# A change to a kernel

A Trainium2 kernel in raw Bass. Each change is traced through the code before it is run; then its result is given, and at the end why.

## The inputs

The reference program's inputs, by name, type and shape:

~~~text
L0_attn_x: float32 [4, 2048, 512]
L0_attn_ln_g: float32 [512]
L0_attn_ln_b: float32 [512]
L0_attn_W_qkv: float32 [512, 1536]
L0_attn_b_qkv: float32 [1536]
L0_attn_W_gate: float32 [512, 512]
L0_attn_b_gate: float32 [512]
L0_attn_W_proj: float32 [512, 512]
L0_attn_b_proj: float32 [512]
L0_ffn_U1: float32 [512, 128]
L0_ffn_V1: float32 [128, 2048]
L0_ffn_b1: float32 [2048]
L0_ffn_U2: float32 [2048, 128]
L0_ffn_V2: float32 [128, 512]
L0_ffn_b2: float32 [512]
~~~

## The kernel

This version passes the check below. Parts that the changes do not touch are left out, as marked.

~~~python
import concourse.bass as bass
from concourse import mybir
from contextlib import ExitStack
F32 = mybir.dt.float32
F32R = mybir.dt.float32r
ALU = mybir.AluOpType
ACT = mybir.ActivationFunctionType
AX = mybir.AxisListType
P = 128
BATCHES = 4
SEQ = 2048
DM = 512
HEAD = 32
DFF = 2048
RANK = 128
KT = DM // P
HPG = P // HEAD
FT = DFF // P
PAIRS = FT // 2
CHUNKS = BATCHES * SEQ // P
POSITIONS = SEQ // P
GROUP = 2 * P
GROUPS = CHUNKS // 2
EPS = 1e-5
NH = DM // HEAD
class Chunk:
    def __init__(self, p, off):
        self.p, self.off = p, off
        self.slot = off % 4
        self.half = off % 2
        m = 4 * p + off if isinstance(p, int) else None
        self.exists = m is None or 0 <= m < CHUNKS
        self.first = m is not None and m < BATCHES
        self.row = (p + off // 4) * P
    def done(self, per=1, i=1):
        return self.p * (4 * per) + (per * self.off + i)
    def dmas(self):
        return self.p * 16 + 16 * (self.off // 4 + 1)
class Group:
    def __init__(self, p, off):
        self.p, self.off = p, off
        g = 2 * p + off if isinstance(p, int) else None
        self.exists = g is None or 0 <= g < GROUPS
    def done(self, per=1, i=1):
        return self.p * (2 * per) + (per * self.off + i)
    def chunk(self, a):
        return Chunk(self.p, 2 * self.off + a)
def wait(eng, sem, value):
    if isinstance(value, int) and value <= 0:
        return
    eng.wait_ge(sem, value)
def steps(eng, step):
    for p in (0, 1):
        for b in range(4):
            step(p, b)
    with eng.Fori(2, POSITIONS - 1) as p:
        for b in range(4):
            step(p, b)
    for p in (POSITIONS - 1, POSITIONS):
        for b in range(4):
            step(p, b)
def block_kernel(nc, x, ln_g, ln_b, w_qkv, b_qkv, w_gate, b_gate, w_proj, b_proj,
                 u1, v1, b1, u2, v2, b2, out, carry_dram):
    ctx = ExitStack()
    with ctx:
        def sb(name, shape, dt=F32):
            return ctx.enter_context(nc.sbuf_tensor(name, shape, dt))
        def sb_over(name, over, shape, dt):
            with nc.sbuf_tensor(name, shape, F32) as first:
                pass
            return first, sb(over, shape, dt)
        def sem(name):
            return ctx.enter_context(nc.semaphore(name))
# ... lines 74 to 79 left out
        GATE, KEY, QUERY, VALUE = range(4)
# ... lines 81 to 83 left out
        cols = sb("cols", [P, FT + 2 * KT])
        b1_cols, g_cols, lnb_cols = cols[:, 0:FT], cols[:, FT:FT + KT], cols[:, FT + KT:FT + 2 * KT]
# ... lines 86 to 90 left out
        x1s = sb("x1s", [P, 4, DM])
# ... lines 92 to 118 left out
        h_full, h_lo = sb_over("h_full", "h_lo", [P, 2, 2 * GROUP], F32R)
        lnb_wide = probs[:, 0, :].rearrange("p (k n) -> p k n", k=KT)
        def bank(name):
            return ctx.enter_context(nc.psum_tensor(name, [P, DM], F32))
        ps_a = bank("ps_a")
        ps_b = bank("ps_b")
        ps_t = bank("ps_t")
        ps_c = bank("ps_c")
        ps_d = bank("ps_d")
        ps_h = [bank("ps_h0"), bank("ps_h1")]
        ps_q = bank("ps_q")
        names = """vectors_turned cols_ready stage_hi stage_lo stage_bias bias_done consts_pool state_zero query_zero
            biases vectors wide bias_ready
            x_stats x_small z_ready xb_ready tz_done zt_hi_ready zt_ready
            gate_done gate_evac gate_sig gate_scale_ready
            key_done key_steps key_ready key_hi_ready key_lo_ready
            query_done query_steps query_ready value_done value_ready
            sums_done den_steps tk_done key_t_hi_ready key_t_ready tq_done query_t_ready
            query_bd_hi_ready query_bd_ready
            scores_done probs_ready state_done state_ready ot_done ot_hi_ready ot_ready
            y_done x1_steps x1_small z1_ready x1b_ready tx_done x1t_hi_ready x1t_ready
            p_done pt_hi_ready pt_ready h_done h_full_ready h_hi_ready h_lo_ready
            qacc_done qt_hi_ready qt_ready result_done result_ready carry_in""".split()
        s = {n: sem(n) for n in names}
        x_in = [sem(f"x_in{i}") for i in range(4)]
        stored = [sem(f"stored{i}") for i in range(4)]
        carry_out = [sem(f"carry_out{i}") for i in range(4)]
        stage_in = [sem(f"stage_in{i}") for i in range(4)]
        wq_v = w_qkv.rearrange("(k p) n -> k p n", p=P)
        wg_v = w_gate.rearrange("(k p) n -> k p n", p=P)
        tiles = [(wg_v[k, :, :], wx_hi[:, k, GATE, :], wx_lo[:, k, GATE, :], None, None) for k in range(KT)]
        for group, third in ((KEY, 1), (QUERY, 0), (VALUE, 2)):
            tiles += [(wq_v[k, :, third * DM:(third + 1) * DM], wx_hi[:, k, group, :],
                       wx_lo[:, k, group, :], k, group) for k in range(KT)]
# ... lines 153 to 160 left out
                          v1_lo[:, four, :].rearrange(flat), None, None))
        for i in range(FT // 4):
            four = slice(4 * i, 4 * i + 4)
            tiles.append((u2[i * DM:(i + 1) * DM, :].rearrange("(k p) n -> p k n", p=P),
                          u2_hi[:, four, :].rearrange(flat), u2_lo[:, four, :].rearrange(flat), None, None))
        tiles.append((v2, v2_hi[:, :], v2_lo[:, :], None, None))
        with_bias = [t for t, tile in enumerate(tiles) if tile[4] is not None]
        bias_order = [KEY, QUERY, VALUE]
        block = ctx.enter_context(nc.Block())
        @block.sync
        def _(sp):
            def load_x(c):
                if not c.exists:
                    return
                wait(sp, s["x1_steps"], Chunk(c.p, c.off - 4).done(3, 1))
                sp.dma_start(xs[:, c.slot, :], x[c.slot, bass.ds(c.row, P), :]).then_inc(x_in[c.slot], 16)
            def store(c):
                sp.wait_ge(s["result_ready"], c.done())
                sp.dma_start(out[c.slot, bass.ds(c.row, P), :], x1s[:, c.slot, :]).then_inc(stored[c.slot], 16)
            at = 0
            for v, k in ((b1, FT), (ln_g, KT), (ln_b, KT)):
                sp.dma_start(vector_rows[at:at + k, :], v.rearrange("(k p) -> k p", p=P))\
                    .then_inc(s["vectors"], 16)
                at += k
            for t, (src, _, _, _, _) in enumerate(tiles):
                slot = x1s[:, t % 4, :]
                if t >= 4:
                    sp.wait_ge(s["stage_lo"], t - 3)
                    used = sum(w <= t - 4 for w in with_bias)
                    if used:
                        sp.wait_ge(s["stage_bias"], used)
                dst = slot if len(src.shape) == 2 else slot.rearrange("p (k n) -> p k n", k=src.shape[1])
                sp.dma_start(dst, src).then_inc(stage_in[t % 4], 16)
                if t < 3:
                    load_x(Chunk(0, t))
            def step(p, b):
                if b % 2:
                    g = Group(p, (b - 5) // 2)
                    for a in range(2):
                        if g.exists:
                            store(g.chunk(a))
                c = Chunk(p, b)
                if c.exists:
                    sp.wait_ge(s["den_steps"], c.done(6, 2))
                    sp.dma_start(carry_dram[c.slot:c.slot + 1, :], key_sums[P - 1:P, :])\
                        .then_inc(carry_out[c.slot], 16)
                after = Chunk(p, b + 1)
                if after.exists and not after.first:
                    sp.wait_ge(carry_out[c.slot], c.dmas())
                    sp.dma_start(key_sums[:, :], carry_dram[after.slot:after.slot + 1, :].broadcast_to([P, DM]))\
                        .then_inc(s["carry_in"], 16)
                load_x(Chunk(p, b + 3))
            steps(sp, step)
            for i in range(4):
                sp.wait_ge(stored[i], 16 * POSITIONS)
                sp.wait_ge(carry_out[i], 16 * POSITIONS)
        @block.gpsimd
        def _(pool):
            E = nc.gpsimd
# ... lines 220 to 223 left out
            E.memset(probs[:, 0, :], 1.0).then_inc(s["consts_pool"], 1)
            pool.wait_ge(s["consts_pool"], 5)
            E.affine_select(out=causal_r[:, :], in_=causal, compare_op=ALU.is_ge, fill=0.0, base=0,
                            pattern=[[1, P]], channel_multiplier=-1).then_inc(s["consts_pool"], 1)
            E.affine_select(out=ident[:, :], in_=ident[:, :], compare_op=ALU.not_equal, fill=1.0, base=0,
                            pattern=[[-1, P]], channel_multiplier=1).then_inc(s["consts_pool"], 1)
            pool.wait_ge(s["cols_ready"], 1)
            for k in range(KT):
                E.tensor_scalar(lnb_wide[:, k, :], lnb_wide[:, k, :], lnb_cols[:, k:k + 1], 0.0,
                                ALU.mult, ALU.add).then_inc(s["wide"], 1)
            def tiny(out_, a, b, op, sem_):
                E.tensor_tensor(out_, a, b, op).then_inc(sem_, 1)
            def small_stats(c):
                if not c.exists:
                    return
                var, r, done = moments[:, c.slot, 1:2], small[:, c.slot, :], s["x_small"]
                pool.wait_ge(s["x_stats"], c.done(2, 2))
                wait(pool, s["value_ready"], Chunk(c.p, c.off - 4).done())
                tiny(r[:, 0:1], var, eps_col[:, :], ALU.add, done)
                pool.wait_ge(done, c.done(6, 1))
                tiny(r[:, 1:2], r[:, 0:1], minus_half[:, :], ALU.pow, done)
                pool.wait_ge(done, c.done(6, 2))
                tiny(r[:, 2:3], r[:, 1:2], r[:, 1:2], ALU.mult, done)
                pool.wait_ge(done, c.done(6, 3))
                tiny(r[:, 3:4], r[:, 2:3], var, ALU.mult, done)
                pool.wait_ge(done, c.done(6, 4))
                tiny(r[:, 5:6], r[:, 3:4], eps_col[:, :], ALU.add, done)
                pool.wait_ge(done, c.done(6, 5))
                tiny(r[:, 4:5], r[:, 5:6], minus_half[:, :], ALU.pow, done)
            def add_bias(c):
                if c.exists:
                    pool.wait_ge(s["z_ready"], c.done())
                    E.tensor_tensor(xs[:, c.slot, :], xs[:, c.slot, :], bias_proj[:, :], ALU.add)\
                        .then_inc(s["xb_ready"], 1)
            pool.wait_ge(s["consts_pool"], 7)
            small_stats(Chunk(0, 0))
            pool.wait_ge(s["biases"], 16 * 6)
            small_stats(Chunk(0, 1))
            add_bias(Chunk(0, 0))
            def h_tail(g, i):
                pool.wait_ge(s["h_hi_ready"], g.done(PAIRS, i + 1))
                E.tensor_tensor(h_lo[:, i % 2, :], h_full[:, i % 2, :], h_hi[:, i % 2, :].bitcast(F32),
                                ALU.subtract).then_inc(s["h_lo_ready"], 1)
            def step(p, b):
                n, c, d = Chunk(p, b), Chunk(p, b - 1), Chunk(p, b - 2)
                ffn = Group(p, (b - 3) // 2) if b % 2 else Group(p, (b - 4) // 2)
                pairs = range(4) if b % 2 else range(4, 8)
                if d.exists:
                    pool.wait_ge(s["z1_ready"], d.done())
                    E.tensor_tensor(x1s[:, d.slot, :], x1s[:, d.slot, :], bias_out[:, :], ALU.add)\
                        .then_inc(s["x1b_ready"], 1)
                if c.exists:
                    if c.first:
                        pool.wait_ge(s["query_zero"], 2)
                    if d.exists:
                        pool.wait_ge(s["x1b_ready"], d.done())
                    if Chunk(p, b + 1).exists:
                        pool.wait_ge(s["x_small"], Chunk(p, b + 1).done(6, 6))
                    elif n.exists:
                        pool.wait_ge(s["x1_small"], d.done(2, 2))
                    for j in range(HPG):
                        rows = slice(HEAD * j, HEAD * (j + 1))
                        pool.wait_ge(s["query_bd_hi_ready"], c.done(HPG, j + 1))
                        if j:
                            pool.wait_ge(s["query_bd_ready"], c.done(HPG, j))
                        E.tensor_tensor(query_bd_lo[rows, :, j, :], query_t[rows, :, :],
                                        query_bd_hi[rows, :, j, :].bitcast(F32), ALU.subtract)\
                            .then_inc(s["query_bd_ready"], 1)
                    pool.wait_ge(s["query_bd_ready"], c.done(HPG, HPG))
                if n.exists:
                    eps_wide = eps_col[:, :].broadcast_to([P, DM])
                    pool.wait_ge(s["key_steps"], n.done(3, 3))
                    E.tensor_tensor(keys[:, n.half, :], keys[:, n.half, :], eps_wide, ALU.add)\
                        .then_inc(s["key_ready"], 1)
                    pool.wait_ge(s["query_steps"], n.done(3, 3))
                    E.tensor_tensor(queries[:, :], queries[:, :], eps_wide, ALU.add)\
                        .then_inc(s["query_ready"], 1)
                if ffn.exists:
                    h_tail(ffn, pairs[0])
                    h_tail(ffn, pairs[1])
                add_bias(Chunk(p, b + 1))
                if n.exists:
                    pool.wait_ge(s["key_hi_ready"], n.done())
                    E.tensor_tensor(key_lo[:, :], keys[:, n.half, :], key_hi[:, :].bitcast(F32),
                                    ALU.subtract).then_inc(s["key_lo_ready"], 1)
                if ffn.exists:
                    h_tail(ffn, pairs[2])
                    h_tail(ffn, pairs[3])
                if c.exists:
                    pool.wait_ge(s["x1_steps"], c.done(3, 3))
                    wait(pool, s["z1_ready"], d.done())
                    tiny(small1[:, 0:1], moments1[:, 1:2], eps_col[:, :], ALU.add, s["x1_small"])
                    pool.wait_ge(s["x1_small"], c.done(2, 1))
                    tiny(small1[:, 1:2], small1[:, 0:1], minus_half[:, :], ALU.pow, s["x1_small"])
                small_stats(Chunk(p, b + 2))
            steps(pool, step)
        @block.scalar
        def _(act):
            E = nc.scalar
            act.dma_start(bias[:, GATE, :], b_gate.rearrange("(a n) -> a n", a=1).broadcast_to([P, DM]))\
                .then_inc(s["biases"], 16)
            b_row = b_qkv.rearrange("(a n) -> a n", a=1)
            for group, third in ((KEY, 1), (QUERY, 0), (VALUE, 2)):
                act.dma_start(bias[:, group, :], b_row[:, third * DM:(third + 1) * DM].broadcast_to([P, DM]))\
                    .then_inc(s["biases"], 16)
            act.dma_start(bias_proj[:, :], b_proj.rearrange("(a n) -> a n", a=1).broadcast_to([P, DM]))\
                .then_inc(s["biases"], 16)
            act.dma_start(bias_out[:, :], b2.rearrange("(a n) -> a n", a=1).broadcast_to([P, DM]))\
                .then_inc(s["biases"], 16)
            act.wait_ge(s["vectors_turned"], 1)
            E.activation(cols[:, :], ps_q[:, 0:FT + 2 * KT], ACT.Copy).then_inc(s["cols_ready"], 1)
            act.wait_ge(s["cols_ready"], 1)
            for t, (_, hi, _, k, _) in enumerate(tiles):
                act.wait_ge(stage_in[t % 4], 16 * (t // 4 + 1))
                scale = 1.0 if k is None else g_cols[:, k:k + 1]
                E.activation(hi, x1s[:, t % 4, :], ACT.Copy, scale=scale).then_inc(s["stage_hi"], 1)
            def z_head(c):
                if c.exists:
                    act.wait_ge(s["tz_done"], c.done())
                    E.activation(zt_hi[:, :, :].rearrange(flat), ps_t[:, :], ACT.Copy)\
                        .then_inc(s["zt_hi_ready"], 1)
            z_head(Chunk(0, 0))
            def gelu(g, i):
                act.wait_ge(s["h_done"], g.done(PAIRS, i + 1))
                for a in range(2):
                    last = E.activation(h_full[:, i % 2, a * GROUP:(a + 1) * GROUP],
                                        ps_h[i % 2][:, a * GROUP:(a + 1) * GROUP], ACT.Gelu_apprx_tanh,
                                        bias=b1_cols[:, 2 * i + a:2 * i + a + 1])
                last.then_inc(s["h_full_ready"], 1)
            def step(p, b):
                n, c, d = Chunk(p, b), Chunk(p, b - 1), Chunk(p, b - 2)
                ffn = Group(p, (b - 3) // 2) if b % 2 else Group(p, (b - 4) // 2)
                pairs = range(4) if b % 2 else range(4, 8)
                if c.exists:
                    act.wait_ge(s["tq_done"], c.done())
                    E.activation(query_t.rearrange(flat), ps_t[:, :], ACT.Copy)\
                        .then_inc(s["query_t_ready"], 1)
                if n.exists:
                    act.wait_ge(s["gate_evac"], n.done())
                    E.activation(gate[:, :], gate[:, :], ACT.Sigmoid, accum_out=gate_sum[:, :])\
                        .then_inc(s["gate_sig"], 1)
                if d.exists:
                    act.wait_ge(s["tx_done"], d.done())
                    E.activation(x1t_hi[:, :, d.half * P:(d.half + 1) * P],
                                 ps_t[:, :].rearrange("p (k n) -> p k n", k=KT), ACT.Copy)\
                        .then_inc(s["x1t_hi_ready"], 1)
                if c.exists:
                    if c.first:
                        act.wait_ge(s["query_zero"], 2)
                    act.wait_ge(s["query_t_ready"], c.done())
                    for j in range(HPG):
                        rows = slice(HEAD * j, HEAD * (j + 1))
                        E.activation(query_bd_hi[rows, :, j, :], query_t[rows, :, :], ACT.Copy)\
                            .then_inc(s["query_bd_hi_ready"], 1)
                if c.exists:
                    act.wait_ge(s["tk_done"], c.done())
                    E.activation(key_t_hi[:, :, :].rearrange(flat), ps_t[:, :], ACT.Copy)\
                        .then_inc(s["key_t_hi_ready"], 1)
                if b % 2 and ffn.exists:
                    act.wait_ge(s["p_done"], ffn.done())
                    E.activation(pt_hi[:, :], ps_c[:, 0:GROUP], ACT.Copy).then_inc(s["pt_hi_ready"], 1)
                if ffn.exists and b % 2 == 0:
                    gelu(ffn, pairs[0])
                if ffn.exists and b % 2:
                    gelu(ffn, pairs[0])
                if ffn.exists:
                    gelu(ffn, pairs[1])
                if n.exists:
                    act.wait_ge(s["key_ready"], n.done())
                    if c.exists:
                        act.wait_ge(s["scores_done"], c.done(KT, 2))
                        act.wait_ge(s["query_bd_ready"], c.done(HPG, HPG))
                    E.activation(key_hi[:, :], keys[:, n.half, :], ACT.Copy).then_inc(s["key_hi_ready"], 1)
                if ffn.exists:
                    gelu(ffn, pairs[2])
                if c.exists:
                    act.wait_ge(s["ot_done"], c.done())
                    E.activation(ot_hi[:, :, :].rearrange(flat), ps_b[:, :], ACT.Copy)\
                        .then_inc(s["ot_hi_ready"], 1)
                z_head(Chunk(p, b + 1))
                if ffn.exists:
                    gelu(ffn, pairs[3])
                    if b % 2 == 0:
                        act.wait_ge(s["qacc_done"], ffn.done())
                        E.activation(qt_hi[:, :], ps_q[:, 0:GROUP], ACT.Copy).then_inc(s["qt_hi_ready"], 1)
            steps(act, step)
        @block.vector
        def _(dve):
            E = nc.vector
            def x_stats_wait(c):
                if c.exists:
                    dve.wait_ge(x_in[c.slot], c.dmas())
                    wait(dve, s["x_small"], Chunk(c.p, c.off - 4).done(6, 6))
            def x_stats(c):
                if c.exists:
                    E.bn_stats(stats[:, c.slot, :], xs[:, c.slot, :]).then_inc(s["x_stats"], 1)
            def x_moments(c):
                if c.exists:
                    E.bn_aggr(moments[:, c.slot, :], stats[:, c.slot, :]).then_inc(s["x_stats"], 1)
            def x_norm(c):
                if c.exists:
                    dve.wait_ge(s["x_small"], c.done(6, 2))
                    before = Chunk(c.p, c.off - 3)
                    if before.exists:
                        dve.wait_ge(s["tx_done"], before.done())
                    E.tensor_scalar(zs[:, :], xs[:, c.slot, :], moments[:, c.slot, 0:1], small[:, c.slot, 1:2],
                                    ALU.subtract, ALU.mult).then_inc(s["z_ready"], 1)
            for half in (query_bd_hi, query_bd_lo):
                E.memset(half[:, :, :, :].rearrange("p k j n -> p (k j n)").bitcast(F32), 0.0)\
                    .then_inc(s["query_zero"], 1)
            E.memset(state_bd[:, :, :, :].rearrange("p b k n -> p (b k n)"), 0.0).then_inc(s["state_zero"], 1)
            for m in range(2):
                x_stats_wait(Chunk(0, m))
                x_stats(Chunk(0, m))
                dve.wait_ge(s["x_stats"], 2 * m + 1)
                x_moments(Chunk(0, m))
            x_norm(Chunk(0, 0))
            dve.wait_ge(s["cols_ready"], 1)
            for t, (_, hi, lo, k, _) in enumerate(tiles):
                dve.wait_ge(s["stage_hi"], t + 1)
                if k is None:
                    E.tensor_tensor(lo, x1s[:, t % 4, :], hi.bitcast(F32), ALU.subtract)\
                        .then_inc(s["stage_lo"], 1)
                else:
                    E.scalar_tensor_tensor(out=lo, in0=x1s[:, t % 4, :], scalar=g_cols[:, k:k + 1],
                                           in1=hi.bitcast(F32), op0=ALU.mult, op1=ALU.subtract)\
                        .then_inc(s["stage_lo"], 1)
            dve.wait_ge(s["biases"], 16 * 6)
            for i, group in enumerate(bias_order):
                dve.wait_ge(s["bias_done"], i + 1)
                ps = (ps_b, ps_c, ps_d)[i]
                E.tensor_tensor(bias[:, group, :], ps[:, :], bias[:, group, :], ALU.add)\
                    .then_inc(s["bias_ready"], 1)
            dve.wait_ge(s["bias_ready"], 3)
            def z_tail(c):
                if c.exists:
                    dve.wait_ge(s["zt_hi_ready"], c.done())
                    E.tensor_tensor(zt_lo[:, :, :].rearrange(flat), ps_t[:, :],
                                    zt_hi[:, :, :].rearrange(flat).bitcast(F32), ALU.subtract)\
                        .then_inc(s["zt_ready"], 1)
            z_tail(Chunk(0, 0))
            def squared_relu(n, done, chain, ps, group, dst, between=lambda: None):
                dve.wait_ge(done, n.done())
                E.scalar_tensor_tensor(out=dst, in0=ps[:, :], scalar=small[:, n.slot, 4:5],
                                       in1=bias[:, group, :], op0=ALU.mult, op1=ALU.add).then_inc(chain, 1)
                dve.wait_ge(chain, n.done(3, 1))
                E.scalar_tensor_tensor(out=dst, in0=dst, scalar=gate_scale[:, 1:2], in1=gate[:, :],
                                       op0=ALU.mult, op1=ALU.mult).then_inc(chain, 1)
                between()
                dve.wait_ge(chain, n.done(3, 2))
                E.scalar_tensor_tensor(out=dst, in0=dst, scalar=0.0, in1=dst, op0=ALU.max, op1=ALU.mult)\
                    .then_inc(chain, 1)
            def h_head(g, i):
                dve.wait_ge(s["h_full_ready"], g.done(PAIRS, i + 1))
                E.tensor_copy(h_hi[:, i % 2, :], h_full[:, i % 2, :]).then_inc(s["h_hi_ready"], 1)
            def step(p, b):
                n, c, d = Chunk(p, b), Chunk(p, b - 1), Chunk(p, b - 2)
                ffn = Group(p, (b - 3) // 2) if b % 2 else Group(p, (b - 4) // 2)
                pairs = range(4) if b % 2 else range(4, 8)
                def x1t_tail():
                    if d.exists:
                        dve.wait_ge(s["x1t_hi_ready"], d.done())
                        part = slice(d.half * P, (d.half + 1) * P)
                        E.tensor_tensor(x1t_lo[:, :, part], ps_t[:, :].rearrange("p (k n) -> p k n", k=KT),
                                        x1t_hi[:, :, part].bitcast(F32), ALU.subtract).then_inc(s["x1t_ready"], 1)
                if n.exists:
                    dve.wait_ge(s["gate_done"], n.done())
                    E.tensor_tensor(gate[:, :], ps_b[:, :], bias[:, GATE, :], ALU.add)\
                        .then_inc(s["gate_evac"], 1)
                    dve.wait_ge(s["gate_sig"], n.done())
                    E.tensor_scalar(gate_scale[:, 0:1], gate_sum[:, :], 1.0 / DM, EPS, ALU.mult, ALU.add)\
                        .then_inc(s["gate_scale_ready"], 1)
# ... lines 496 to 528 left out
                    h_head(ffn, pairs[0])
                if n.exists:
                    dve.wait_ge(s["value_done"], n.done())
                    E.scalar_tensor_tensor(out=values[:, n.half, :], in0=ps_a[:, :],
                                           scalar=small[:, n.slot, 4:5], in1=bias[:, VALUE, :],
                                           op0=ALU.mult, op1=ALU.add).then_inc(s["value_ready"], 1)
                if ffn.exists and b % 2:
                    h_head(ffn, pairs[0])
                if ffn.exists:
                    h_head(ffn, pairs[1])
                if c.exists:
                    for ft in range(KT):
                        ps = (ps_c, ps_d)[ft % 2]
# ... lines 542 to 564 left out
                if n.exists:
                    den_steps = s["den_steps"]
                    dve.wait_ge(s["sums_done"], n.done())
                    if c.exists:
                        dve.wait_ge(carry_out[c.slot], c.dmas())
                    if n.first:
                        E.tensor_copy(key_sums[:, :], ps_b[:, :]).then_inc(den_steps, 1)
# ... lines 572 to 575 left out
                    dve.wait_ge(s["query_ready"], n.done())
                    E.tensor_tensor(gate[:, :], key_sums[:, :], queries[:, :], ALU.mult).then_inc(den_steps, 1)
                    dve.wait_ge(den_steps, n.done(6, 2))
                    E.tensor_reduce(den[:, 0, :], gate[:, :].rearrange("p (h d) -> p h d", d=HEAD), AX.X,
                                    ALU.add).then_inc(den_steps, 1)
                    dve.wait_ge(den_steps, n.done(6, 3))
                    E.tensor_scalar(den[:, 1, :], den[:, 0, :], EPS, None, ALU.add).then_inc(den_steps, 1)
                    dve.wait_ge(den_steps, n.done(6, 4))
                    E.reciprocal(den[:, 2, :], den[:, 1, :]).then_inc(den_steps, 1)
                    dve.wait_ge(den_steps, n.done(6, 5))
                    by_head = queries[:, :].rearrange("p (h d) -> p h d", d=HEAD)
                    E.tensor_tensor(by_head, by_head, den[:, 2, :].unsqueeze(2).broadcast_to([P, NH, HEAD]),
                                    ALU.mult).then_inc(den_steps, 1)
                if c.exists:
                    dve.wait_ge(s["y_done"], c.done())
# ... lines 591 to 596 left out
                    dve.wait_ge(s["x1_steps"], c.done(3, 1))
                    E.bn_stats(stats1[:, :], x1s[:, c.slot, :]).then_inc(s["x1_steps"], 1)
                    dve.wait_ge(s["x1_steps"], c.done(3, 2))
                    wait(dve, s["x1_small"], d.done(2, 2))
# ... lines 601 to 607 left out
                if c.exists:
# ... lines 609 to 614 left out
                    E.tensor_scalar(zs[:, :], x1s[:, c.slot, :], moments1[:, 0:1], small1[:, 1:2],
                                    ALU.subtract, ALU.mult).then_inc(s["z1_ready"], 1)
                x_moments(ahead)
                if ffn.exists and b % 2 == 0:
# ... lines 619 to 623 left out
        def _(pe):
            E = nc.tensor
            def product(ps, weights, moving, start=True, stop=True):
                last = len(weights) - 1
                for i, ((wh, wl), (mh, ml)) in enumerate(zip(weights, moving)):
                    E.matmul(ps, wh, mh, start=start and i == 0, stop=False)
                    E.matmul(ps, wh, ml, start=False, stop=False)
                    mm = E.matmul(ps, wl, mh, start=False, stop=stop and i == last)
                return mm
            def transpose4(src, done):
                for k in range(KT):
                    mm = E.transpose(ps_t[:, k * P:(k + 1) * P], src[:, k * P:(k + 1) * P], ident[:, :])
                mm.then_inc(done, 1)
            def project(group, ps, done):
                product(ps[:, :], [(zt_hi[:, k, :], zt_lo[:, k, :]) for k in range(KT)],
                        [(wx_hi[:, k, group, :], wx_lo[:, k, group, :]) for k in range(KT)]).then_inc(done, 1)
            pe.wait_ge(s["vectors"], 48)
            pe.wait_ge(s["consts_pool"], 7)
            rows = FT + 2 * KT
            E.transpose(ps_q[:, 0:rows], vector_rows, ident[0:rows, 0:rows]).then_inc(s["vectors_turned"], 1)
            pe.wait_ge(s["wide"], KT)
            for i, t in enumerate(with_bias):
                k, group = tiles[t][3], tiles[t][4]
                pe.wait_ge(stage_in[t % 4], 16 * (t // 4 + 1))
                ps = (ps_b, ps_c, ps_d)[bias_order.index(group)]
                mm = E.matmul(ps[:, :], lnb_wide[:, k, :], x1s[:, t % 4, :], start=k == 0, stop=k == KT - 1)
                mm.then_inc(s["stage_bias"], 1)
                if k == KT - 1:
                    pe.wait_ge(s["stage_bias"], i + 1)
                    E.transpose(ps_q[:, 0:P], ident[:, :], ident[:, :]).then_inc(s["bias_done"], 1)
            def tz(c):
                if not c.exists:
                    return
                pe.wait_ge(s["z_ready"], c.done())
                before = Chunk(c.p, c.off - 2)
                if before.exists:
                    pe.wait_ge(s["key_t_ready"], before.done())
                transpose4(zs, s["tz_done"])
            tz(Chunk(0, 0))
            def h_pair(g, i):
                if i == 0:
                    pe.wait_ge(s["pt_ready"], g.done())
                if i >= 2:
                    pe.wait_ge(s["h_full_ready"], g.done(PAIRS, i - 1))
                else:
                    wait(pe, s["h_full_ready"], Group(g.p, g.off - 1).done(PAIRS, PAIRS - 1 + i))
                for a in range(2):
                    j = 2 * i + a
                    mm = product(ps_h[i % 2][:, a * GROUP:(a + 1) * GROUP], [(v1_hi[:, j, :], v1_lo[:, j, :])],
                                 [(pt_hi[:, :], pt_lo[:, :])])
                mm.then_inc(s["h_done"], 1)
            def q_pair(g, i):
                pe.wait_ge(s["h_lo_ready"], g.done(PAIRS, i + 1))
                if i == 0:
                    wait(pe, s["qt_ready"], Group(g.p, g.off - 1).done())
                cols = [slice(a * GROUP, (a + 1) * GROUP) for a in range(2)]
                mm = product(ps_q[:, 0:GROUP], [(u2_hi[:, 2 * i + a, :], u2_lo[:, 2 * i + a, :]) for a in range(2)],
                             [(h_hi[:, i % 2, q], h_lo[:, i % 2, q]) for q in cols],
                             start=i == 0, stop=i == PAIRS - 1)
                if i == PAIRS - 1:
                    mm.then_inc(s["qacc_done"], 1)
            def step(p, b):
                n, c, d = Chunk(p, b), Chunk(p, b - 1), Chunk(p, b - 2)
                ffn = Group(p, (b - 3) // 2) if b % 2 else Group(p, (b - 4) // 2)
                result = Group(p, (b - 5) // 2) if b % 2 else None
                pairs = range(4) if b % 2 else range(4, 8)
                if n.exists:
                    pe.wait_ge(s["zt_ready"], n.done())
                    if c.exists:
                        pe.wait_ge(s["den_steps"], c.done(6, 1))
                    else:
                        pe.wait_ge(s["stage_lo"], len(tiles))
                        pe.wait_ge(s["bias_ready"], 3)
                    project(GATE, ps_b, s["gate_done"])
                if c.exists:
                    pe.wait_ge(s["den_steps"], c.done(6, 6))
                    if n.exists:
                        pe.wait_ge(s["zt_ready"], n.done())
# ... lines 702 to 732 left out
                        pe.wait_ge(s["x1t_ready"], d.done())
                    else:
                        pe.wait_ge(s["query_t_ready"], c.done())
                    pe.wait_ge(s["key_ready"], c.done())
                    transpose4(keys[:, c.half, :], s["tk_done"])
                if b % 2 and ffn.exists:
                    pe.wait_ge(s["x1t_ready"], d.done())
                    pe.wait_ge(s["state_ready"], d.done())
                    if result.exists:
                        pe.wait_ge(s["result_ready"], result.chunk(1).done())
                    product(ps_c[:, 0:GROUP], [(u1_hi[:, k, :], u1_lo[:, k, :]) for k in range(KT)],
                            [(x1t_hi[:, k, :], x1t_lo[:, k, :]) for k in range(KT)]).then_inc(s["p_done"], 1)
                if ffn.exists and b % 2 == 0:
# ... lines 746 to 760 left out
                    def earlier(fts):
                        if not c.first:
                            for ft in fts:
                                E.matmul(ps_b[:, ft * P:(ft + 1) * P], state_bd[:, c.slot, ft, :],
                                         query_t[:, ft, :], start=ft == 0, stop=False, skip_group_check=True)
# ... lines 766 to 783 left out
                    def mix(ft):
                        pe.wait_ge(s["probs_ready"], c.done(KT, ft + 1))
                        for j in range(HPG):
                            h = ft * HPG + j
                            mm = E.matmul(ps_b[HEAD * j:HEAD * (j + 1), ft * P:(ft + 1) * P],
                                          values[:, c.half, h * HEAD:(h + 1) * HEAD],
                                          probs[:, ft % 2, j * P:(j + 1) * P],
                                          start=c.first and ft == 0, stop=True,
                                          tile_position=(0, HEAD * j), skip_group_check=True)
                        return mm
# ... lines 794 to 809 left out
                if c.exists:
# ... lines 811 to 813 left out
                    for ft in range(KT):
                        cols = slice(ft * P, (ft + 1) * P)
                        mm = E.matmul(ps_c[:, cols], keys[:, c.half, cols], values[:, c.half, cols],
                                      start=True, stop=True)
                    mm.then_inc(s["state_done"], 1)
                    mix(3).then_inc(s["ot_done"], 1)
                tz(Chunk(p, b + 1))
# ... lines 821 to 825 left out
                        pe.wait_ge(s["ot_ready"], c.done())
                    pe.wait_ge(s["key_lo_ready"], n.done())
                    E.matmul(ps_b[:, :], causal_r[:, :], key_hi[:, :], start=True, stop=False)
                    E.matmul(ps_b[:, :], causal_r[:, :], key_lo[:, :], start=False, stop=True)\
                        .then_inc(s["sums_done"], 1)
                if c.exists:
                    pe.wait_ge(s["ot_ready"], c.done())
                    if n.exists:
                        pe.wait_ge(s["value_ready"], n.done())
                    elif d.exists:
                        pe.wait_ge(s["x1_steps"], d.done(3, 1))
                    product(ps_a[:, :], [(ot_hi[:, k, :], ot_lo[:, k, :]) for k in range(KT)],
                            [(wp_hi[:, k, :], wp_lo[:, k, :]) for k in range(KT)]).then_inc(s["y_done"], 1)
# ... lines 839 to 841 left out
_INS = ['L0_attn_x', 'L0_attn_ln_g', 'L0_attn_ln_b', 'L0_attn_W_qkv', 'L0_attn_b_qkv', 'L0_attn_W_gate',
        'L0_attn_b_gate', 'L0_attn_W_proj', 'L0_attn_b_proj', 'L0_ffn_U1', 'L0_ffn_V1', 'L0_ffn_b1',
        'L0_ffn_U2', 'L0_ffn_V2', 'L0_ffn_b2']
def kernel(**inputs):
# ... lines 846 to 851 left out
    for name in _INS:
        a = _np.ascontiguousarray(inputs[name])
        arrays[name] = a
        args.append(nc.dram_tensor(name, a.shape, _mybir.dt.from_np(a.dtype), kind="ExternalInput").ap())
    out = nc.dram_tensor("out", (BATCHES, SEQ, DM), _mybir.dt.float32, kind="ExternalOutput").ap()
    carry_dram = nc.dram_tensor("carry_rows", (BATCHES, DM), _mybir.dt.float32, kind="Internal").ap()
# ... lines 858 to 861 left out
~~~

## The check

Each version is built for the chip and then run in the instruction-level simulator with its race detector on. The run must end, and the outputs must be finite and agree with the reference within bounds. A version can fail by a data race, a semaphore race, a deadlock, NaN or inf, wrong values, a read of memory that it has not written, or a refusal by the build. The simulator fills memory that was never written with NaN and refuses most reads of bytes that still belong to an earlier tile.

## Change 1, to the kernel above

~~~diff
--- before.py
+++ after.py
@@ -128,7 +128,7 @@
         ps_h = [bank("ps_h0"), bank("ps_h1")]
         ps_q = bank("ps_q")
         names = """vectors_turned cols_ready stage_hi stage_lo stage_bias bias_done consts_pool state_zero query_zero
-            biases vectors wide bias_ready
+            biases late_biases vectors wide bias_ready
             x_stats x_small z_ready xb_ready tz_done zt_hi_ready zt_ready
             gate_done gate_evac gate_sig gate_scale_ready
             key_done key_steps key_ready key_hi_ready key_lo_ready
@@ -143,7 +143,7 @@
         x_in = [sem(f"x_in{i}") for i in range(4)]
         stored = [sem(f"stored{i}") for i in range(4)]
         carry_out = [sem(f"carry_out{i}") for i in range(4)]
-        stage_in = [sem(f"stage_in{i}") for i in range(4)]
+        stage_in = [sem(f"stage_in{i}") for i in range(6)]
         wq_v = w_qkv.rearrange("(k p) n -> k p n", p=P)
         wg_v = w_gate.rearrange("(k p) n -> k p n", p=P)
         tiles = [(wg_v[k, :, :], wx_hi[:, k, GATE, :], wx_lo[:, k, GATE, :], None, None) for k in range(KT)]
@@ -164,6 +164,12 @@
             tiles.append((u2[i * DM:(i + 1) * DM, :].rearrange("(k p) n -> p k n", p=P),
                           u2_hi[:, four, :].rearrange(flat), u2_lo[:, four, :].rearrange(flat), None, None))
         tiles.append((v2, v2_hi[:, :], v2_lo[:, :], None, None))
+        FIRST = 4 * KT
+        early_tiles = [range(FIRST, FIRST + 3), range(FIRST + 7, FIRST + 10)]
+        late_tiles = [range(FIRST + 3, FIRST + 7), range(FIRST + 10, len(tiles))]
+        def stage(t):
+            i = t % 6
+            return x1s[:, i, :] if i < 4 else h_full[:, i - 4, :]
         with_bias = [t for t, tile in enumerate(tiles) if tile[4] is not None]
         bias_order = [KEY, QUERY, VALUE]
         block = ctx.enter_context(nc.Block())
@@ -182,18 +188,25 @@
                 sp.dma_start(vector_rows[at:at + k, :], v.rearrange("(k p) -> k p", p=P))\
                     .then_inc(s["vectors"], 16)
                 at += k
-            for t, (src, _, _, _, _) in enumerate(tiles):
-                slot = x1s[:, t % 4, :]
-                if t >= 4:
-                    sp.wait_ge(s["stage_lo"], t - 3)
-                    used = sum(w <= t - 4 for w in with_bias)
-                    if used:
-                        sp.wait_ge(s["stage_bias"], used)
-                dst = slot if len(src.shape) == 2 else slot.rearrange("p (k n) -> p k n", k=src.shape[1])
-                sp.dma_start(dst, src).then_inc(stage_in[t % 4], 16)
-                if t < 3:
-                    load_x(Chunk(0, t))
+            def load_tiles(ts):
+                for t in ts:
+                    src, slot = tiles[t][0], stage(t)
+                    if t >= 6:
+                        sp.wait_ge(s["stage_lo"], t - 5)
+                        used = sum(w <= t - 6 for w in with_bias)
+                        if used:
+                            sp.wait_ge(s["stage_bias"], used)
+                    dst = slot if len(src.shape) == 2 else slot.rearrange("p (k n) -> p k n", k=src.shape[1])
+                    sp.dma_start(dst, src).then_inc(stage_in[t % 6], 16)
+            load_x(Chunk(0, 0))
+            load_tiles(range(8))
+            load_x(Chunk(0, 1))
+            load_tiles(range(8, FIRST))
+            load_x(Chunk(0, 2))
+            load_tiles(range(FIRST, FIRST + 6))
             def step(p, b):
+                if isinstance(p, int) and 4 * p + b < 2:
+                    load_tiles((range(FIRST + 6, FIRST + 9), range(FIRST + 9, len(tiles)))[b])
                 if b % 2:
                     g = Group(p, (b - 5) // 2)
                     for a in range(2):
@@ -257,8 +270,8 @@
                         .then_inc(s["xb_ready"], 1)
             pool.wait_ge(s["consts_pool"], 7)
             small_stats(Chunk(0, 0))
-            pool.wait_ge(s["biases"], 16 * 6)
             small_stats(Chunk(0, 1))
+            pool.wait_ge(s["late_biases"], 16 * 2)
             add_bias(Chunk(0, 0))
             def h_tail(g, i):
                 pool.wait_ge(s["h_hi_ready"], g.done(PAIRS, i + 1))
@@ -290,6 +303,8 @@
                                         query_bd_hi[rows, :, j, :].bitcast(F32), ALU.subtract)\
                             .then_inc(s["query_bd_ready"], 1)
                     pool.wait_ge(s["query_bd_ready"], c.done(HPG, HPG))
+                if ffn.exists and b % 2 == 0:
+                    h_tail(ffn, pairs[0])
                 if n.exists:
                     eps_wide = eps_col[:, :].broadcast_to([P, DM])
                     pool.wait_ge(s["key_steps"], n.done(3, 3))
@@ -299,7 +314,8 @@
                     E.tensor_tensor(queries[:, :], queries[:, :], eps_wide, ALU.add)\
                         .then_inc(s["query_ready"], 1)
                 if ffn.exists:
-                    h_tail(ffn, pairs[0])
+                    if b % 2:
+                        h_tail(ffn, pairs[0])
                     h_tail(ffn, pairs[1])
                 add_bias(Chunk(p, b + 1))
                 if n.exists:
@@ -322,21 +338,25 @@
             E = nc.scalar
             act.dma_start(bias[:, GATE, :], b_gate.rearrange("(a n) -> a n", a=1).broadcast_to([P, DM]))\
                 .then_inc(s["biases"], 16)
+            act.wait_ge(s["vectors_turned"], 1)
+            E.activation(cols[:, :], ps_q[:, 0:FT + 2 * KT], ACT.Copy).then_inc(s["cols_ready"], 1)
+            act.wait_ge(s["cols_ready"], 1)
+            def tile_heads(ts):
+                for t in ts:
+                    _, hi, _, k, _ = tiles[t]
+                    act.wait_ge(stage_in[t % 6], 16 * (t // 6 + 1))
+                    scale = 1.0 if k is None else g_cols[:, k:k + 1]
+                    E.activation(hi, stage(t), ACT.Copy, scale=scale).then_inc(s["stage_hi"], 1)
+            tile_heads(range(6))
             b_row = b_qkv.rearrange("(a n) -> a n", a=1)
             for group, third in ((KEY, 1), (QUERY, 0), (VALUE, 2)):
                 act.dma_start(bias[:, group, :], b_row[:, third * DM:(third + 1) * DM].broadcast_to([P, DM]))\
                     .then_inc(s["biases"], 16)
+            tile_heads(range(6, FIRST))
             act.dma_start(bias_proj[:, :], b_proj.rearrange("(a n) -> a n", a=1).broadcast_to([P, DM]))\
-                .then_inc(s["biases"], 16)
+                .then_inc(s["late_biases"], 16)
             act.dma_start(bias_out[:, :], b2.rearrange("(a n) -> a n", a=1).broadcast_to([P, DM]))\
-                .then_inc(s["biases"], 16)
-            act.wait_ge(s["vectors_turned"], 1)
-            E.activation(cols[:, :], ps_q[:, 0:FT + 2 * KT], ACT.Copy).then_inc(s["cols_ready"], 1)
-            act.wait_ge(s["cols_ready"], 1)
-            for t, (_, hi, _, k, _) in enumerate(tiles):
-                act.wait_ge(stage_in[t % 4], 16 * (t // 4 + 1))
-                scale = 1.0 if k is None else g_cols[:, k:k + 1]
-                E.activation(hi, x1s[:, t % 4, :], ACT.Copy, scale=scale).then_inc(s["stage_hi"], 1)
+                .then_inc(s["late_biases"], 16)
             def z_head(c):
                 if c.exists:
                     act.wait_ge(s["tz_done"], c.done())
@@ -354,6 +374,8 @@
                 n, c, d = Chunk(p, b), Chunk(p, b - 1), Chunk(p, b - 2)
                 ffn = Group(p, (b - 3) // 2) if b % 2 else Group(p, (b - 4) // 2)
                 pairs = range(4) if b % 2 else range(4, 8)
+                if isinstance(p, int) and 4 * p + b < 2:
+                    tile_heads(early_tiles[b])
                 if c.exists:
                     act.wait_ge(s["tq_done"], c.done())
                     E.activation(query_t.rearrange(flat), ps_t[:, :], ACT.Copy)\
@@ -394,6 +416,8 @@
                         act.wait_ge(s["scores_done"], c.done(KT, 2))
                         act.wait_ge(s["query_bd_ready"], c.done(HPG, HPG))
                     E.activation(key_hi[:, :], keys[:, n.half, :], ACT.Copy).then_inc(s["key_hi_ready"], 1)
+                if isinstance(p, int) and 4 * p + b < 2:
+                    tile_heads(late_tiles[b])
                 if ffn.exists:
                     gelu(ffn, pairs[2])
                 if c.exists:
@@ -432,23 +456,29 @@
                 E.memset(half[:, :, :, :].rearrange("p k j n -> p (k j n)").bitcast(F32), 0.0)\
                     .then_inc(s["query_zero"], 1)
             E.memset(state_bd[:, :, :, :].rearrange("p b k n -> p (b k n)"), 0.0).then_inc(s["state_zero"], 1)
-            for m in range(2):
+            def first_stats(m):
                 x_stats_wait(Chunk(0, m))
                 x_stats(Chunk(0, m))
                 dve.wait_ge(s["x_stats"], 2 * m + 1)
                 x_moments(Chunk(0, m))
+            first_stats(0)
             x_norm(Chunk(0, 0))
             dve.wait_ge(s["cols_ready"], 1)
-            for t, (_, hi, lo, k, _) in enumerate(tiles):
-                dve.wait_ge(s["stage_hi"], t + 1)
-                if k is None:
-                    E.tensor_tensor(lo, x1s[:, t % 4, :], hi.bitcast(F32), ALU.subtract)\
-                        .then_inc(s["stage_lo"], 1)
-                else:
-                    E.scalar_tensor_tensor(out=lo, in0=x1s[:, t % 4, :], scalar=g_cols[:, k:k + 1],
-                                           in1=hi.bitcast(F32), op0=ALU.mult, op1=ALU.subtract)\
-                        .then_inc(s["stage_lo"], 1)
-            dve.wait_ge(s["biases"], 16 * 6)
+            def tile_tails(ts):
+                for t in ts:
+                    _, hi, lo, k, _ = tiles[t]
+                    dve.wait_ge(s["stage_hi"], t + 1)
+                    if k is None:
+                        E.tensor_tensor(lo, stage(t), hi.bitcast(F32), ALU.subtract)\
+                            .then_inc(s["stage_lo"], 1)
+                    else:
+                        E.scalar_tensor_tensor(out=lo, in0=stage(t), scalar=g_cols[:, k:k + 1],
+                                               in1=hi.bitcast(F32), op0=ALU.mult, op1=ALU.subtract)\
+                            .then_inc(s["stage_lo"], 1)
+            tile_tails(range(10))
+            first_stats(1)
+            tile_tails(range(10, FIRST))
+            dve.wait_ge(s["biases"], 16 * 4)
             for i, group in enumerate(bias_order):
                 dve.wait_ge(s["bias_done"], i + 1)
                 ps = (ps_b, ps_c, ps_d)[i]
@@ -486,6 +516,8 @@
                         part = slice(d.half * P, (d.half + 1) * P)
                         E.tensor_tensor(x1t_lo[:, :, part], ps_t[:, :].rearrange("p (k n) -> p k n", k=KT),
                                         x1t_hi[:, :, part].bitcast(F32), ALU.subtract).then_inc(s["x1t_ready"], 1)
+                if isinstance(p, int) and 4 * p + b < 2:
+                    tile_tails(early_tiles[b])
                 if n.exists:
                     dve.wait_ge(s["gate_done"], n.done())
                     E.tensor_tensor(gate[:, :], ps_b[:, :], bias[:, GATE, :], ALU.add)\
@@ -532,6 +564,8 @@
                     E.scalar_tensor_tensor(out=values[:, n.half, :], in0=ps_a[:, :],
                                            scalar=small[:, n.slot, 4:5], in1=bias[:, VALUE, :],
                                            op0=ALU.mult, op1=ALU.add).then_inc(s["value_ready"], 1)
+                if isinstance(p, int) and 4 * p + b < 2:
+                    tile_tails(late_tiles[b])
                 if ffn.exists and b % 2:
                     h_head(ffn, pairs[0])
                 if ffn.exists:
@@ -644,9 +678,9 @@
             pe.wait_ge(s["wide"], KT)
             for i, t in enumerate(with_bias):
                 k, group = tiles[t][3], tiles[t][4]
-                pe.wait_ge(stage_in[t % 4], 16 * (t // 4 + 1))
+                pe.wait_ge(stage_in[t % 6], 16 * (t // 6 + 1))
                 ps = (ps_b, ps_c, ps_d)[bias_order.index(group)]
-                mm = E.matmul(ps[:, :], lnb_wide[:, k, :], x1s[:, t % 4, :], start=k == 0, stop=k == KT - 1)
+                mm = E.matmul(ps[:, :], lnb_wide[:, k, :], stage(t), start=k == 0, stop=k == KT - 1)
                 mm.then_inc(s["stage_bias"], 1)
                 if k == KT - 1:
                     pe.wait_ge(s["stage_bias"], i + 1)
@@ -692,7 +726,7 @@
                     if c.exists:
                         pe.wait_ge(s["den_steps"], c.done(6, 1))
                     else:
-                        pe.wait_ge(s["stage_lo"], len(tiles))
+                        pe.wait_ge(s["stage_lo"], FIRST)
                         pe.wait_ge(s["bias_ready"], 3)
                     project(GATE, ps_b, s["gate_done"])
                 if c.exists:
@@ -736,6 +770,8 @@
                     pe.wait_ge(s["key_ready"], c.done())
                     transpose4(keys[:, c.half, :], s["tk_done"])
                 if b % 2 and ffn.exists:
+                    if isinstance(p, int) and p == 0:
+                        pe.wait_ge(s["stage_lo"], len(tiles))
                     pe.wait_ge(s["x1t_ready"], d.done())
                     pe.wait_ge(s["state_ready"], d.done())
                     if result.exists:
@@ -829,6 +865,8 @@
                     E.matmul(ps_b[:, :], causal_r[:, :], key_lo[:, :], start=False, stop=True)\
                         .then_inc(s["sums_done"], 1)
                 if c.exists:
+                    if c.first:
+                        pe.wait_ge(s["stage_lo"], FIRST + KT)
                     pe.wait_ge(s["ot_ready"], c.done())
                     if n.exists:
                         pe.wait_ge(s["value_ready"], n.done())
~~~

### Trace

1. Hunks in order:
- `late_biases` is a new semaphore. `stage_in` grows from 4 to 6.
- `FIRST = 16`, `early_tiles`, `late_tiles` and `stage(t)` appear. Staging slots are x1s[0..3] plus h_full[0..1].
- SP: tile loads are split into 0..7, 8..15, 16..21, then 22..24 in step 0 and 25.. in step 1. x loads sit between them.
- Pool: `small_stats(Chunk(0, 1))` goes before the bias wait, which becomes late_biases 32. On even b, `h_tail(ffn, pairs[0])` goes before the key and query additions.
- ACT: the cols copy comes earlier, heads are split, bias DMAs are interleaved, and early and late heads run in steps 0 and 1.
- DVE: `first_stats(1)` runs after ten tails, `biases` needs 64, and early and late tails run in the steps.
- PE: stage_in is indexed mod 6. stage_lo waits are 16 before GATE, 20 before y, and len(tiles) before the first p product.

2. Tile count. Gate, key, query and value take 16. The part after is partly left out. The shapes suggest wp 4, u1 1 and v1 4, then u2 4 and v2 1, giving 30. Printed ranges for step 0 are 16..18 and 19..22; for step 1 they are 23..25 and 26..29. They are contiguous, so `stage_hi, t+1` and the count stage_lo stay in tile order on ACT and DVE. That wp is tiles 16..19 rests on left-out lines.

3. Is h_full a legal staging slot? It is F32 [P, 2, 512], so `h_full[:, i - 4, :]` has a row of 512 like an x1s slot. h_lo lies over the same bytes. The first h_full write in the group code is gelu at p=0, b=3. It waits h_done, and PE issues h_pair after p, which follows `pe.wait_ge(s["stage_lo"], len(tiles))`. Every DVE staging read has finished by then, and each implies its ACT read (stage_hi) and its DMA (stage_in). The same chain comes before the first h_lo write.

4. Slot reuse. t=6 reuses slot 0 and waits stage_lo 1; no bias tile is <= 0. t=10 reuses slot 4 and waits stage_lo 5 and stage_bias 1, so PE has read tile 4. t=21 waits stage_lo 16 and stage_bias 12. t=29 waits stage_lo 24. One DMA per slot semaphore is in flight, so `16 * (t // 6 + 1)` cannot be met by a mixture: t=4 needs 16, t=10 needs 32 on stage_in[4]. The Trainium skill's DMA page says only the full sixteen per transfer shows that data landed, and that is what is awaited.

5. Startup, is there a cycle? SP loads x0 and tiles 0..5, then t=6,7 need stage_lo 1,2. DVE reaches tails after first_stats(0) and x_norm(0), which need x_in[0] and Pool's x_small 2. Pool first needs cols_ready, from ACT after the PE transpose; none of these needs a tile. Tails 0..9 need t=8,9, loaded with stage_lo 3,4. first_stats(1) needs x1, issued after t=7. PE bias matmuls need `wide` from Pool, issued before any stats. ACT issues the qkv bias DMAs after head 5, with no later dependency, so DVE's 64 arrives. z_head(0) needs tz, after the bias loop, and z_ready 1. It closes.

6. Bias readers. GATE, KEY, QUERY and VALUE are the four `biases` DMAs, and DVE waits 64. bias_proj and bias_out count 32 on late_biases, awaited before the first `add_bias`; the bias_out read comes later on Pool. All the readers are covered.

7. Step 0. SP loads 22..24 on stage_lo 17..19, the early tails. Besides zt_ready, GATE needs only stage_lo 16 and bias_ready 3. ACT's late heads 19..22 follow key_hi, which needs Pool's key_ready and hence DVE's key steps; DVE's late tails follow value_ready, so key steps are already issued. Tile 22 needs stage_lo 17, met. SP then waits den_steps 2, later in DVE step 0, with no tile wait in that path after tile 22.

8. Step 1. Tile 25 needs stage_lo 20, and SP arrives after step 0's den_steps. DVE's early tails 23..25 run before gate; no SP wait for a tile load depends on step 1's gate. Late heads 26..29 on ACT follow key_hi(1), which waits `scores_done, c.done(KT, 2)` = 2. DVE's late tails come before its probability loop. Would scores 0 and 1 need probs? They use `(ps_c, ps_d)[ft % 2]`, two banks, so a pair can be issued before any probability is read. The PE order there is left out; no printed line makes score 1 wait for probs_ready. Query_bd_ready comes from Pool before its key additions and query_bd_hi_ready from ACT before key_hi. No cycle in the printed lines.

9. x1s as chunk data. Chunk 0's x1 is written by DVE in step 1 after y_done, later in DVE order than tails 26..29. Slot 0's last tile is 24, slot 3's is 27. Pool's x1s addition starts at step 2, behind z1_ready. PE reads of x1s ended before bias_done 3. No reader or DMA remains.

10. New weight waits. y of chunk 0 waits stage_lo 20, and c.first repeats it for chunks 0..3. `p == 0` with odd b and an existing group is b=3 only (b=1 gives group -1). u1, v1, u2 and v2 are first used at or after that p product. The `isinstance` guards keep the loop register out of comparisons.

11. Moved h_tail, even b, pair 4. It waits h_hi_ready for pair 4. DVE's h_head(4) is before value_done; ACT's gelu(4) is before its key_ready wait; PE's h_pair position is partly left out, after tk_done, which needs key_ready of the previous chunk. Does any need this chunk's key_ready? The printed wait for it (ACT key_hi) comes after gelu(4), and DVE's wait for query_ready in den after h_head(4). Pool's query_bd work, needed by PE, still precedes. In the Fori body the same order holds, and h_tail order stays 4,5,6,7 so h_lo_ready counts hold.

12. Pool's small_stats(1) before add_bias needs x_stats 4, from DVE's first_stats(1), which needs only Pool's x_small 2 earlier. x_small order is unchanged: chunk 0, then chunk 1. Semaphores grow by three, to about 89 of 256 on the core, of which some are reserved.

13. No fault appears. The riskiest access is staging through h_full under h_lo, closed by `pe.wait_ge(s["stage_lo"], len(tiles))` before the first p product. The remaining doubt is a deadlock in step 1 through the left-out score order. The forecast is that the version passes.

Verdict before the run: it passes the check (chance of passing: 82 in 100).

### Result

The version passed the check.

## Why change 1 passed

A near version failed with a semaphore race:

~~~text
SemaphoreRace: DVE (I-2048) waits for semaphore $109 biases >= 64, which can be met by Activation (I-1301) (incremented it to 16), Activation (I-1317) (incremented it to 32), Activation (I-1318) (incremented it to 48), Activation (I-1319) (incremented it to 64) and also by Activation (I-1318) (incremented it to 48), Activation (I-1319) (incremented it to 64), Activation (I-1340) (incremented it to 80), Activation (I-1341) (incremented it to 96): on hardware the wait may pass after either.
~~~

From that version to this one:

~~~diff
--- before.py
+++ after.py
@@ -129,5 +129,5 @@
         ps_q = bank("ps_q")
         names = """vectors_turned cols_ready stage_hi stage_lo stage_bias bias_done consts_pool state_zero query_zero
-            biases vectors wide bias_ready
+            biases late_biases vectors wide bias_ready
             x_stats x_small z_ready xb_ready tz_done zt_hi_ready zt_ready
             gate_done gate_evac gate_sig gate_scale_ready
@@ -272,5 +272,5 @@
             small_stats(Chunk(0, 0))
             small_stats(Chunk(0, 1))
-            pool.wait_ge(s["biases"], 16 * 6)
+            pool.wait_ge(s["late_biases"], 16 * 2)
             add_bias(Chunk(0, 0))
             def h_tail(g, i):
@@ -355,7 +355,7 @@
             tile_heads(range(6, FIRST))
             act.dma_start(bias_proj[:, :], b_proj.rearrange("(a n) -> a n", a=1).broadcast_to([P, DM]))\
-                .then_inc(s["biases"], 16)
+                .then_inc(s["late_biases"], 16)
             act.dma_start(bias_out[:, :], b2.rearrange("(a n) -> a n", a=1).broadcast_to([P, DM]))\
-                .then_inc(s["biases"], 16)
+                .then_inc(s["late_biases"], 16)
             def z_head(c):
                 if c.exists:
~~~

The weakest place is the DVE wait `dve.wait_ge(s["biases"], 16 * 4)`. ACT issues six bias DMAs, and the last two (`bias_proj`, `bias_out`) follow `tile_heads(range(6, FIRST))`. Nothing makes ACT hold them until DVE has passed its wait or until the first four have landed. DVE reaches that wait after tail 15, which itself needs `stage_hi` 16, so all six can be in flight.

The lines that keep it right are the two `.then_inc(s["late_biases"], 16)` and Pool's wait for `16 * 2`. `biases` then gets four increments, 64 in all, and `late_biases` two, 32 in all, so each wait needs every increment its semaphore ever gets.

The near version put all six on `biases`. Its message says 64 can be met by I-1301, I-1317, I-1318 and I-1319, or by I-1318, I-1319, I-1340 and I-1341. The last two are likely the `bias_proj` and `bias_out` loads. DVE could then read `bias` rows that had not landed.

The rule comes from the message and agrees with the Trainium skill's DMA page: completion is not in issue order, even from one engine, and DMAs in flight on one semaphore can fill each other's count. The kernel before the change waited `16 * 6`, the full total, on both DVE and Pool, which protected it.

On a chip. No chip run of this version is shown, and a pass in the simulator leaves that open.

The trace in hindsight. The forecast was right. Step 6 decided it: four increments make 64 on `biases`, two make 32 on `late_biases`. It closes by count, without saying that a shared semaphore would let the later pair meet the 64, and step 13 ranks the h_full staging as the riskiest access instead.

One number is off, in step 12: "about 89 of 256". The names list has 72 entries and the indexed semaphores are 4 + 4 + 4 + 6 = 18, so 90, plus any in left-out lines.

Steps 2, 8 and 11 rested in part on left-out lines: the order of the tiles after 16, the order of the scores on PE, and the place of `h_pair`. The pass settles in the simulator the deadlock doubt of step 8 and the order in step 11.

To carry over. When a wait for all DMAs on a semaphore is lowered to a part of them, check that the later DMAs increment another semaphore, or are not issued until that wait has passed or the DMAs it counts have completed; issue order on one engine does not decide which completions fill the count.
